# A change to a kernel

A Trainium2 kernel in raw Bass. Each change is traced through the code before it is run; then its result is given, and at the end why.

## The inputs

The reference program's inputs, by name, type and shape:

~~~text
x: float32 [256, 1024]
src: int32 [8192]
dst: int32 [8192]
L0_gnn_W_hh: float32 [2048, 1024]
L0_gnn_b_hh: float32 [1024]
L0_gnn_W_oo: float32 [2048, 1024]
L0_gnn_b_oo: float32 [1024]
L0_gnn_W_ho: float32 [2048, 1024]
L0_gnn_b_ho: float32 [1024]
L0_gnn_W_a: float32 [1024, 1]
L0_gnn_b_a: float32 [1]
L0_gnn_W_hn: float32 [2048, 1024]
L0_gnn_b_hn: float32 [1024]
L0_gnn_W_on: float32 [2048, 1024]
L0_gnn_b_on: float32 [1024]
L0_ffn_hasher_w: float32 [32, 1024]
L0_ffn_keys: float32 [256, 32]
L0_ffn_values_down: float32 [256, 1024, 32]
L0_ffn_values_up: float32 [256, 32, 1024]
L0_ffn_scale: float32 [1]
~~~

## The kernel

This version passes the check below. Parts that the changes do not touch are left out, as marked.

~~~python
# ... lines 1 to 4 stand in the diff
F32 = mybir.dt.float32
F32R = mybir.dt.float32r
BF16 = mybir.dt.bfloat16
F16 = mybir.dt.float16
I32 = mybir.dt.int32
U32 = mybir.dt.uint32
ACT = mybir.ActivationFunctionType
RMAX = bass.bass_isa.ReduceOp.max
P = 128
N = 256
NT = N // P
D = 1024
C = D // P
HALF = 512
# ... lines 19 to 25 left out
JT = ET - HEAD
# ... lines 27 to 32 left out
CHUNK = 4
# ... lines 34 to 48 left out
PD = 32
# ... lines 50 to 55 left out
PER = 12
# ... lines 57 to 61 left out
COLD = (XP - FIRST_COLD) // PER
PAIRS = (COLD + 1) // 2
SLOTS = 64
PERW = PER * PD
BLK = PERW // P
SMALL = PERW * C
RAWS = 4
BATCHES = (PAIRS + 1) // 2
# ... lines 70 to 72 left out
def gnn_ffn(nc, x, src, dst, W_hh, b_hh, W_oo, b_oo, W_ho, b_ho, W_a, b_a, W_hn, b_hn, W_on, b_on,
            hasher_w, keys, values_down, values_up, scale, out):
    ctx = ExitStack()
    with ctx:
        def sb(name, shape, dt=F32, where=ctx):
            return where.enter_context(nc.sbuf_tensor(name, shape, dt))
        def sem(name):
            return ctx.enter_context(nc.semaphore(name))
        with ExitStack() as beneath:
            below_first = sb("below_first", [P, SMALL], F32, beneath)
            sum_hi = sb("sum_hi", [P, D], F32R, beneath)[:]
            below_second = sb("below_second", [P, SMALL], F32, beneath)
            sum_lo = sb("sum_lo", [P, D], F32R, beneath)[:]
        raw = sb("raw", [P, 2, UNIT])
        whi = sb("whi", [P, 2, UNIT], F32R)
        wlo = sb("wlo", [P, 2, UNIT], F32R)
        with ExitStack() as beneath:
            ring = sb("ring", [P, 2, 4, P], F32R, beneath)
        with ExitStack() as beneath:
            keep = sb("keep", [P, 5, JT], F32, beneath)
# ... lines 93 to 99 stand in the diff
        iota = sb("iota", [P, N])
        iota16 = sb("iota16", [P, N], F16)
        small = sb("small", [P, 48])
        node, block_pos, rel_neg, spare, row_no, scale_b, ba_b = (
            small[:, a:b] for a, b in ((0, 2), (2, 6), (6, 7), (7, 8), (8, 9), (9, 10), (10, 11)))
        sel_ones = small[0:5, 11:12]
        ident = sb("ident", [P, P])
        ident16 = sb("ident16", [P, P], F16)
        ones16 = sb("ones16", [P, P], F16)
        below16 = sb("below16", [P, P], F16)
        stats = sb("stats", [P, NT, 2, 6])
        mv = sb("mv", [P, NT, 2])
        ln = sb("ln", [P, 5, NT])
        with ExitStack() as ordering:
            pick = sb("pick", [P, NT, COLD, SLOTS], F32R, ordering)
# ... lines 115 to 129 left out
            with ExitStack() as hot:
                gT_hi = sb("gT_hi", [P, 2 * PERW], F32R, hot)
                gT_lo = sb("gT_lo", [P, 2 * PERW], F32R, hot)
            packed_even = sb("packed_even", [P, 4 * PERW], F32R, ordering)
# ... lines 134 to 176 left out
                earlier = sb("earlier", [JT, NBK, JT], F16, sorting)
# ... lines 178 to 194 left out
        def node_hot(w, count=1):
            kept, at = ((node_first, w) if w < IN_NF else (node_tail, w - IN_NF) if w < WN - IN_RAW
                        else (node_last, w - (WN - IN_RAW)))
            some = kept[:, at:at + count, :]
            return some[:, 0, :] if count == 1 else some
# ... lines 200 to 237 left out
        cold_even = sb("cold_even", [P, C * 4 * 2 * SLOTS], F32R)
# ... lines 239 to 245 left out
        cold_route = sb("cold_route", [P, PAIRS, PER])
        cold_x = [part.rearrange("p (c j a s) -> p c j a s", c=C, j=4, a=2)
                  for part in (cold_even[:], nT[:].rearrange("p c n -> p (c n)")[:, 0:C * 4 * 2 * SLOTS])]
        packed = [g.rearrange("p (a b q s) -> p a b q s", a=2, b=BLK, q=3) for g in (packed_even[:, 0:6 * BLK * SLOTS], packed_odd[:])]
        last_hi, last_lo = (cold_even[:, k * D:(k + 1) * D] for k in range(2))
        before_silu, other_half = act_g[:, 1, 0:PERW], gw[:, 1, 0:PERW]
        rows_hi2, rows_lo2 = ([w[:, t, SMALL:UNIT].rearrange("p (c q) -> p c q", c=C) for t in range(NT)]
                              for w in (whi, wlo))
        ps = ctx.enter_context(nc.psum_tensor("ps", [P, 8 * HALF], F32))
        def bank(b, n=1):
            return ps[:, b * HALF:(b + n) * HALF]
# ... lines 257 to 380 left out
        put_ready = sem("put_ready")
        xhi_moved = sem("xhi_moved")
        xhi_ready = sem("xhi_ready")
        xlo_moved = sem("xlo_moved")
        xlo_ready = sem("xlo_ready")
        lo_across = sem("lo_across")
        down_added = sem("down_added")
# ... lines 388 to 401 left out
        def rows(w, half, quarter):
            v = w[half * D:(half + 1) * D, :].rearrange("(c p) n -> p c n", c=C)
            return v[:, 4 * quarter:4 * quarter + 4, :]
        unit_source = [rows(w, h, q) for w in (W_hh, W_oo, W_ho) for h in range(2) for q in range(2)]
        unit_source += [rows(w, h, q) for h in range(2) for w in (W_hn, W_on) for q in range(2)]
# ... lines 407 to 420 left out
        def sides(i):
            return range(min(2, COLD - 2 * i))
# ... lines 423 to 426 left out
        for i in range(PAIRS):
            units += [("down", 2 * i + a) for a in sides(i)]
            units += [("up", 2 * i - 2 + a) for a in sides(i - 1) if i]
        units += [("up", 2 * PAIRS - 2 + a) for a in sides(PAIRS - 1)]
# ... lines 431 to 438 left out
        def up_unit(i, a):
            return unit_no["up", 2 * i + a]
        def turn_of(n):
            return SLOT_W + 1 + n // 2
        def ring_half(t, n, j):
            if t is raw:
                flat = raw_ring[n % RAWS]
                if n in down_units:
                    return flat.rearrange("p (n c w) -> p c n w", n=PER, c=C)[:, 4 * j:4 * j + 4, :, :]
                return flat.rearrange("p (b h n) -> p b h n", b=BLK, h=2)[:, :, j, :]
            flat = t[:, n % 2, j * SMALL // 2:(j + 1) * SMALL // 2]
            return flat.rearrange("p (c n w) -> p c n w", c=4, n=PER) if n in down_units else\
                flat.rearrange("p (b n) -> p b n", b=BLK)
        def up_bank(i):
# ... lines 453 to 458 stand in the diff
            return aT[:, c, NH:NH + P] if t == 0 else aT[:, c, N:N + P]
        def rows_lo(aT, c, t):
            if t:
                return aT[:, c, N + P:N + 2 * P]
            return aT[:, c, 2 * N:2 * N + P]
        def all_lo_first(aT, cs=slice(0, C)):
            return aT[:, cs, 0:N].rearrange("p c (a n) -> p c a n", n=NH)[:, :, 0:4:3, :]
        def halves(cn):
            return cn.rearrange("p c (a n) -> p c a n", n=NH)
        def table_pieces(h, t):
            return (slice(0, HALF), slice(HALF, D)) if h and t else (slice(0, D),)
        def pieces_before(k, h, t, n):
# ... lines 471 to 473 left out
        def _(sp):
# ... lines 475 to 507 left out
            for n, (kind, k) in enumerate(units):
                first = TWINS * k + (HOTS * TWINS if kind in ("down", "up") else 0)
                twins = nc.values_load_multi_w_load_instructions(
                    by_rank[0:1, first:first + TWINS], engines=[sp.engine], min_val=0, max_val=XT - 1,
                    skip_runtime_bounds_check_because="a permutation of the pairs of experts, from counted comparisons")[1]
# ... lines 513 to 525 left out
            for n in range(2 * NT):
                t, cols = n % 2, slice((n // 2) * HALF, (n // 2 + 1) * HALF)
# ... lines 528 to 531 left out
        def _(pool):
# ... lines 533 to 636 left out
                                    allow_small_or_imprecise_dtypes=True))
            nc.gpsimd.tensor_scalar(tie_row[:, 0:FIXED], iota[:, 0:FIXED], -4096.0, 65536.0, ALU.mult, ALU.add)\
                .then_inc(consts, 1)
            nc.gpsimd.tensor_scalar(tie_row[:, FIXED:XT], iota[:, FIXED:XT], -1.0 / XT, float(XT - 1) / XT, ALU.mult,
                                    ALU.add).then_inc(consts, 1)
            def choose(pair):
                for j in (2 * pair + a for a in sides(pair)):
                    for t in range(NT):
                        last = nc.gpsimd.tensor_scalar(pick[:, t, j, :], iota16[:, 1:SLOTS + 1], taken[:, t, j:j + 1], None,
                                                       ALU.is_equal)
                last.then_inc(pick_ready, 1)
            def rows_rest(t):
# ... lines 649 to 658 stand in the diff
            for t in range(NT):
                pool.wait_ge(norm_ready, NT + t + 1)
                nc.gpsimd.tensor_tensor(xt[:, t, :], xt[:, t, :], nf[:, t, :], ALU.add).then_inc(x3_ready, 1)
            last_hot = hot_up_unit(HOTS - 1)
            pool.wait_ge(x3_ready, NT)
            pool.wait_ge(used[last_hot % 2], 2 * turn_of(last_hot) + 2)
            for i in range(2):
                for part in range(2):
                    last = nc.gpsimd.tensor_scalar(packed[i][:, part, :, 1, :],
                                                   iota[:, 0:SLOTS].unsqueeze(1).to_broadcast([P, BLK, SLOTS]),
                                                   0.0, None, ALU.mult)
            last.then_inc(zeros_ready, 1)
        @block.scalar
        def _(act):
# ... lines 673 to 679 left out
            def turn_hi(k, t):
                act.wait_ge(turned, NT * k + t + 1)
                to = (NH, N)[t] if k == 0 else t * P
                nc.scalar.activation(nT[:, :, to:to + P], turned_cn[k][t], ACT.Copy).then_inc(turned_hi, 1)
            def hi(s, n, first=False, down=False, parts=(0, 1)):
                for j in parts:
# ... lines 686 to 688 left out
                    nc.scalar.activation(half(whi, s, j, down), half(raw, s, j, down), ACT.Copy)\
                        .then_inc(hi_ready[s], 1)
            root(1, 0, NT)
            for t in range(NT):
                act.wait_ge(norm_ready, t + 1)
                nc.scalar.activation(nf_hi[:, t, :], nf[:, t, :], ACT.Copy).then_inc(nfhi_ready, 1)
            def feature_hi(h):
                act.wait_ge(feat_done, h + 1)
                nc.scalar.activation(feat_hi[:, C * h:C * h + C, :].rearrange("p c e -> p (c e)"),
                                     bank(4 + 2 * h, 2), ACT.Copy).then_inc(feathi_ready, 1)
# ... lines 699 to 706 left out
            nc.scalar.activation(bias_hi[:], bias[:], ACT.Copy).then_inc(bias_ready, 1)
            hi(1, 1)
            hi(0, 2)
            def table_hi(k, h, tiles=range(NT)):
                for t in tiles:
# ... lines 712 to 714 left out
                    for n, cols in enumerate(table_pieces(h, t)):
# ... lines 716 to 719 left out
                        for q in (2 * t, 2 * t + 1):
                            at = STACK_HI[q]
                            nc.scalar.activation((tab_src, tab_dst)[h][at:at + NH, STACK_BLOCK[q], cols],
                                                 bank(4 * h + 2 * t, 2)[at:at + NH, cols], ACT.Copy).then_inc(tabhi_ready, 1)
            def rank_rows():
                act.wait_ge(ranked, 1)
                for k in range(2):
                    last = nc.scalar.activation(place[:, 8 * k:8 * k + 8, :].rearrange("p k j -> p (k j)"),
                                                bank(6 + k)[:, 0:8 * JT], ACT.Copy)
                nc.scalar.activation(total[:], bank(7)[:, HALF - NBK:HALF], ACT.Copy).then_inc(rank_out, 1)
            def destination_columns(n):
# ... lines 731 to 733 left out
                first, count = CHUNK * n, min(CHUNK, JT - CHUNK * n)
                if n:
                    act.wait_ge(dstcol_ready, n)
                for j in range(first, first + count):
# ... lines 738 to 741 left out
                for j in range(first, first + count):
# ... lines 743 to 823 left out
            nc.scalar.activation(ex_16[:], ex[:], ACT.Copy).then_inc(ex_ready, 1)
# ... lines 825 to 834 left out
            for b in range(4):
                nc.scalar.activation(pT[(b % 2) * NH:(b % 2) * NH + NH, b // 2, :].rearrange("p (k n) -> p k n", k=4),
                                     pairs_hl(b)[:, :, 0, :], ACT.Copy).then_inc(pT_hi, 1)
            for j in range(2):
                act.wait_ge(zn_ready, j + 1)
                cs = slice(4 * j, 4 * j + 4)
                nc.scalar.activation(zT[:, cs, NH:NH + P], high_cn[:, cs, 0:P], ACT.Copy)
                nc.scalar.activation(zT[:, cs, N:N + P], high_cn[:, cs, P:N], ACT.Copy).then_inc(zhi_ready, 1)
# ... lines 843 to 846 left out
            nc.scalar.activation(fold[0:NH, :], bank(0, 2)[NH:P, :], ACT.Copy).then_inc(fold_ready, 1)
# ... lines 848 to 850 left out
            nc.scalar.activation(fold[NH:P, :], bank(4, 2)[0:NH, :], ACT.Copy).then_inc(fold_ready, 1)
# ... lines 852 to 866 left out
            def ring_hi(n, parts=(0, 1)):
                for j in parts:
                    act.wait_ge(raw_loaded[n % RAWS], 16 * TWINS * (n // RAWS + 1))
                    act.wait_ge(used[n % 2], 2 * turn_of(n) + (j - 1))
                    nc.scalar.activation(ring_half(whi, n, j), ring_half(raw, n, j), ACT.Copy)\
                        .then_inc(hi_ready[n % 2], 1)
            def rows_part(t):
                act.wait_ge(used[t], 2 * (SLOT_W + 1))
                nc.scalar.activation(rows_hi2[t], nf[:, t, :].rearrange("p (q c) -> p c q", c=C), ACT.Copy)\
                    .then_inc(rowshi_ready, 1)
            def hot_silu(u):
                n = hot_down_unit(u)
                act.wait_ge(used[n % 2], 2 * turn_of(n) + 2)
                nc.scalar.activation(act_g[:, :, 0:PERW], bank(4, 2).rearrange("p (t n) -> p t n", t=NT)[:, :, 0:PERW],
                                     ACT.Silu).then_inc(silu_ready, 1)
            def send_across(i, a):
                n = down_unit(i, a)
                act.wait_ge(used[n % 2], 2 * turn_of(n) + 2)
                to, other = (slice(a * SLOTS, (a + 1) * SLOTS), slice((1 - a) * SLOTS, (2 - a) * SLOTS))
                nc.scalar.activation(other_half[to, :], bank(4 + a)[other, 0:PERW], ACT.Copy).then_inc(lo_across, 1)
            def cold_silu(i):
                rows = slice(0, len(sides(i)) * SLOTS)
                act.wait_ge(down_added, 2 * i + len(sides(i)))
                nc.scalar.activation(act_g[rows, 0, 0:PERW], before_silu[rows, :], ACT.Silu).then_inc(silu_ready, 1)
            def gT_hi_part(g, to, turned_cols):
                act.wait_ge(gT_done, g + 1)
                nc.scalar.activation(to, turned_cols, ACT.Copy).then_inc(gThi_ready, 1)
            def cold_gT_hi(i):
                act.wait_ge(gT_done, 1 + HOTS + i + 1)
                some = slice(0, len(sides(i)))
                nc.scalar.activation(packed[i % 2][:, 0, :, 0:3:2, :][:, :, some, :],
                                     bank(4)[:, 0:PERW].rearrange("p (b t s) -> p b t s", b=BLK, t=2)[:, :, some, :],
                                     ACT.Copy).then_inc(gThi_ready, 1)
            def x_hi_part(b, step):
                act.wait_ge(xhi_moved, 4 * b + step + 1)
                js = slice(0, cold_tiles(b))
                nc.scalar.activation(cold_x[b % 2][:, 2 * step:2 * step + 2, js, 0, :],
                                     bank(4).rearrange("p (c j s) -> p c j s", c=2, j=4)[:, :, js, :], ACT.Copy)\
                    .then_inc(xhi_ready, 1)
            def put_part(i):
                act.wait_ge(put_turned, i + 1)
# ... lines 908 to 914 stand in the diff
                nc.scalar.activation(sums_of(i)[0][:, h * HALF:(h + 1) * HALF], bank(up_bank(i) + h), ACT.Copy)\
                    .then_inc(sumhi_ready, 1)
            rows_part(0)
            gT_hi_part(0, gT_first_hi[:].rearrange("p b n -> p (b n)"), bank(6, 2))
            ring_hi(0)
            ring_hi(1)
            rows_part(1)
            ring_hi(2, (0,))
            hot_silu(0)
            ring_hi(2, (1,))
            gT_hi_part(1, gT_hi[:], bank(6, 2)[:, 0:2 * PERW])
            ring_hi(3, (0,))
            hot_silu(1)
            ring_hi(3, (1,))
            ring_hi(4, (0,))
            gT_hi_part(2, gT_hi[:], bank(6, 2)[:, 0:2 * PERW])
            ring_hi(4, (1,))
            ring_hi(5, (0,))
            hot_silu(2)
            ring_hi(5, (1,))
            ring_hi(6, (0,))
            gT_hi_part(3, gT_hi[:], bank(6, 2)[:, 0:2 * PERW])
            ring_hi(6, (1,))
            x_hi_part(0, 0)
            x_hi_part(0, 1)
            ring_hi(7, (0,))
            x_hi_part(0, 2)
            x_hi_part(0, 3)
            ring_hi(7, (1,))
# ... lines 944 to 979 stand in the diff
                sum_hi_part(PAIRS - 1, h)
        @block.vector
        def _(dve):
            links = [0]
            def link(ins):
                links[0] += 1
                ins.then_inc(chain, 1)
                dve.wait_ge(chain, links[0])
            def lo(s, n, down=False, parts=(0, 1)):
                for j in parts:
                    dve.wait_ge(hi_ready[s], 2 * n + (j + 1))
# ... lines 991 to 993 left out
            def layer_norm(k, tiles, meanwhile=None):
                for t in tiles:
                    if k == 1:
                        dve.wait_ge(x_loaded[t], 16)
                    for j in range(2):
                        last = nc.vector.bn_stats(stats[:, t, j, :], xt[:, t, j * HALF:(j + 1) * HALF])
# ... lines 1000 to 1063 left out
            def bucket_counts():
                dve.wait_ge(counted, 1)
                link(nc.vector.tensor_copy(count16[:], bank(7)[0:JT, HALF - 2 * NBK:HALF - NBK]))
# ... lines 1067 to 1069 left out
            def places():
# ... lines 1071 to 1075 left out
                for n, step in enumerate((1, 2, 4, 8)):
                    now = windows[:, n % 2, :]
                    nc.vector.tensor_copy(now[:, 0:step], before[:, 0:step])
                    link(nc.vector.tensor_tensor(now[:, step:NBK], before[:, step:NBK], before[:, 0:NBK - step], ALU.add))
# ... lines 1080 to 1257 left out
            for some, at in ((slice(0, NH), 4), (slice(NH, WN), 5)):
                count = some.stop - some.start
                last = nc.vector.tensor_tensor(
                    block_peak[:, some, :].rearrange("p w (b k) -> p w b k", k=2),
                    bank(at)[:, 0:8 * count].rearrange("p (w b k) -> p w b k", b=4, k=2),
                    in_block[:, some, :].unsqueeze(3).to_broadcast([P, count, 4, 2]), ALU.mult)
# ... lines 1264 to 1428 left out
            def cold_weights(n):
                dve.wait_ge(weights_moved, n + 1)
                for a in range(2):
                    some = slice(4 * n, 4 if n == 0 else (COLD + 1 - a) // 2)
                    count = some.stop - some.start
                    rows = slice(a * SLOTS, (a + 1) * SLOTS)
                    last = nc.vector.tensor_copy(cold_route[rows, some, :],
                                                 bank(7)[rows, XP:XP + 2 * PER * count]
                                                 .rearrange("p (i a e) -> p i a e", a=2, e=PER)[:, :, a, :])
                last.then_inc(weights_ready, 1)
            def add_down(i, a):
                dve.wait_ge(lo_across, 2 * i + a + 1)
                rows = slice(a * SLOTS, (a + 1) * SLOTS)
                nc.vector.tensor_tensor(before_silu[rows, :], bank(4 + a)[rows, 0:PERW], other_half[rows, :], ALU.add)\
                    .then_inc(down_added, 1)
            def interleaved(rows, t):
                return [g[rows, t, 0:PERW].rearrange(order, b=BLK, k=2, m=2)
# ... lines 1446 to 1456 left out
            def weigh(g, count, first):
                dve.wait_ge(silu_ready, g + 1)
                for t in range(NT):
                    w = route[:, t, first:first + count].unsqueeze(2).to_broadcast([P, count, PD])
                    last = nc.vector.tensor_tensor(gw[:, t, 0:count * PD].rearrange("p (n w) -> p n w", n=count),
                                                   act_g[:, t, 0:count * PD].rearrange("p (n w) -> p n w", n=count), w,
                                                   ALU.mult)
                last.then_inc(gw_ready, 1)
            def cold_weigh(i):
                dve.wait_ge(silu_ready, 1 + HOTS + i + 1)
                count = len(sides(i)) * SLOTS
                to, of = interleaved(slice(0, count), 0)
                w = cold_route[0:count, i, :].rearrange("p (b m k) -> p m b k", b=BLK, m=2)
                for m in range(2):
                    last = nc.vector.tensor_tensor(to[:, m], of[:, m],
                                                   w[:, m].unsqueeze(3).to_broadcast([count, BLK, 2, PD]), ALU.mult)
# ... lines 1473 to 1476 left out
            def ring_lo(n, parts=(0, 1)):
                for j in parts:
                    dve.wait_ge(hi_ready[n % 2], 2 * turn_of(n) + j + 1)
                    nc.vector.tensor_tensor(ring_half(wlo, n, j), ring_half(raw, n, j), ring_half(whi, n, j).bitcast(F32),
                                            ALU.subtract).then_inc(lo_ready[n % 2], 1)
            def cold_gT_lo(i):
                dve.wait_ge(gThi_ready, 1 + HOTS + i + 1)
                some = slice(0, len(sides(i)))
                of_hi, of_lo = (packed[i % 2][:, part, :, 0:3:2, :][:, :, some, :] for part in range(2))
                nc.vector.tensor_tensor(of_lo, bank(4)[:, 0:PERW].rearrange("p (b t s) -> p b t s", b=BLK, t=2)[:, :, some, :],
                                        of_hi.bitcast(F32), ALU.subtract).then_inc(gTlo_ready, 1)
            def x_lo_part(b, step):
                dve.wait_ge(xlo_moved, 4 * b + step + 1)
                js = slice(0, cold_tiles(b))
                nc.vector.tensor_copy(cold_x[b % 2][:, 2 * step:2 * step + 2, js, 1, :],
                                      bank(5).rearrange("p (c j s) -> p c j s", c=2, j=4)[:, :, js, :]).then_inc(xlo_ready, 1)
            def sum_lo_part(i, h):
                dve.wait_ge(sumhi_ready, 2 * i + h + 1)
                cols = slice(h * HALF, (h + 1) * HALF)
# ... lines 1496 to 1506 left out
            ring_lo(0)
            slots_taken()
            ring_lo(1)
            hot_weigh(0)
            ring_lo(2)
            gT_lo_part(1, gT_lo[:], gT_hi[:], bank(6, 2)[:, 0:2 * PERW])
            ring_lo(3, (0,))
            hot_weigh(1)
            ring_lo(3, (1,))
            cold_weights(0)
            ring_lo(4, (0,))
            gT_lo_part(2, gT_lo[:], gT_hi[:], bank(6, 2)[:, 0:2 * PERW])
            ring_lo(4, (1,))
            ring_lo(5, (0,))
            hot_weigh(2)
            ring_lo(5, (1,))
            ring_lo(6, (0,))
            gT_lo_part(3, gT_lo[:], gT_hi[:], bank(6, 2)[:, 0:2 * PERW])
            ring_lo(6, (1,))
            x_lo_part(0, 0)
            x_lo_part(0, 1)
            ring_lo(7, (0,))
            x_lo_part(0, 2)
            x_lo_part(0, 3)
            ring_lo(7, (1,))
            for i in range(PAIRS):
                nxt = [up_unit(i, a) for a in sides(i)] if i == PAIRS - 1 else [down_unit(i + 1, a) for a in sides(i + 1)]
                if i == 0:
                    add_down(0, 0)
                    ring_lo(nxt[0], (0,))
                    add_down(0, 1)
                    cold_weigh(0)
                    ring_lo(nxt[0], (1,))
                    cold_gT_lo(0)
                    cold_weights(1)
                    x_lo_part(1, 0)
# ... lines 1543 to 1548 stand in the diff
                ring_lo(up_unit(i - 1, 0), (1,))
                if len(sides(i)) == 2:
# ... lines 1551 to 1566 stand in the diff
                sum_lo_part(PAIRS - 1, h)
            dve.wait_ge(x3_ready, NT)
            for n in range(2 * NT):
                t, cols = n % 2, slice((n // 2) * HALF, (n // 2 + 1) * HALF)
                dve.wait_ge(summed, n + 1)
                nc.vector.scalar_tensor_tensor(out=xt[:, t, cols], in0=bank(2 * t + n // 2), scalar=scale_b[:, 0:1],
                                               in1=xt[:, t, cols], op0=ALU.mult, op1=ALU.add).then_inc(out_ready, 1)
        @block.tensor
        def _(pe):
            def transpose(o, i):
                k = i.shape[0]
                return nc.tensor.transpose(o, i, ident[0:k, 0:k])
# ... lines 1579 to 1588 left out
            for n, pair in enumerate(((0, 2), (1, 3), (4, 6), (5, 7))):
                for parts, ready in ((nf_hi, nfhi_ready), (nf_lo, nflo_ready)):
                    for t in range(NT):
                        if n == 0:
                            pe.wait_ge(ready, t + 1)
                        for c in pair:
                            last = nc.tensor.matmul(ps[:, 4 * HALF + c * N:4 * HALF + (c + 1) * N],
# ... lines 1596 to 1606 left out
            def add_bias(o, rows, g, start=True, stop=False):
                cols = slice(g * HALF, (g + 1) * HALF)
                nc.tensor.matmul(o, rows, bias_hi[:, cols], start=start, stop=False)
                return nc.tensor.matmul(o, rows, bias_lo[:, cols], start=False, stop=stop)
            w_hi = [whi[:, s, :].rearrange("p (c n) -> p c n", c=4) for s in range(2)]
            w_lo = [wlo[:, s, :].rearrange("p (c n) -> p c n", c=4) for s in range(2)]
            def window_values(k, g, most):
                some = slice(g * REGS, min((g + 1) * REGS, WN))
                return nc.values_load_multi_w_load_instructions(
                    win_row[0:1, k, some], engines=[pe.engine], min_val=0, max_val=most,
                    skip_runtime_bounds_check_because="a count of 0 to 3 of comparisons, times a constant")[1]
            def gather(q, hot, a, b, first=False):
                for h in range(2):
                    if first and h:
                        pe.wait_ge(tablo_ready, 20)
                    nc.tensor.matmul(bank(q + h), hot[:, 0, :], src_rows[:, bass.ds(a + h * HALF, HALF)],
                                     start=True, stop=False)
                    last = nc.tensor.matmul(bank(q + h), hot[:, 1, :], dst_rows[:, bass.ds(b + h * HALF, HALF)],
                                            start=False, stop=True)
                last.then_inc(gathered, 1)
            def gather_head(i):
                q, oh = 2 * pair_of(i), ohx[:, i % 2, :, :]
                for side, tab in enumerate((tab_src, tab_dst)):
                    for n, b in enumerate(STACK_BLOCK):
                        for h in range(2):
                            if i == 1:
                                pe.wait_ge(tablo_ready, 4 * side + n + 1 + (2 * h if side and n > 1 else 0))
                            last = nc.tensor.matmul(bank(q + h), oh[:, 4 * side + b, :],
                                                    tab[:, b, h * HALF:(h + 1) * HALF],
                                                    start=side == 0 and n == 0, stop=side == 1 and n == 3)
                last.then_inc(gathered, 1)
            def count_buckets():
                pe.wait_ge(bucket_ready, 1)
                for k in range(NBK):
                    last = nc.tensor.matmul(bank(7)[0:JT, HALF - 2 * NBK + k:HALF - 2 * NBK + k + 1],
                                            in_bucket[:, k, :], ones16[:, 0:1], start=True, stop=True)
                last.then_inc(counted, 1)
            def rank_edges():
                pe.wait_ge(counts_ready, 1)
                nc.tensor.matmul(bank(7)[:, HALF - NBK:HALF], ones16[0:JT, :], count16[:], start=True, stop=True)
# ... lines 1647 to 1672 left out
            def between(k, h, c):
# ... lines 1674 to 1687 left out
            def project(k, h):
# ... lines 1689 to 1692 left out
                def add(c, t, gs=range(2)):
                    s, cc = c // 4, c % 4
                    for g in gs:
                        last = three(bank(4 * h + 2 * t + g), rows_hi(nT, c, t), rows_lo(nT, c, t),
                                     w_hi[s][:, cc, g * HALF:(g + 1) * HALF],
                                     w_lo[s][:, cc, g * HALF:(g + 1) * HALF],
# ... lines 1699 to 1704 left out
                for c in range(together):
# ... lines 1706 to 1712 left out
                    between(k, h, c)
# ... lines 1714 to 1731 left out
            for h in range(2):
                for s in range(2):
                    if h == 0:
                        pe.wait_ge(featlo_ready, s + 1)
                    for cc in range(4):
# ... lines 1737 to 1739 left out
                        for g in range(2):
                            last = three(bank(4 + g), feat_hi[:, 2 * c + h, :], feat_lo[:, 2 * c + h, :],
                                         w_hi[s][:, cc, g * HALF:(g + 1) * HALF],
                                         w_lo[s][:, cc, g * HALF:(g + 1) * HALF],
# ... lines 1744 to 1793 left out
            def node_bias(first_bank, k, rows=P, start=True):
                for g in range(2):
                    add_bias(bank(first_bank + g)[0:rows, :], sel[:, k, 0:rows], g, start=start)
            def unit_ready(u, j):
                pe.wait_ge(lo_ready[u % 2], 2 * (u // 2) + j + 1)
            def both_slice(first_bank, aT, at, u, k, start=False, stop=False):
# ... lines 1800 to 1802 left out
                for g in range(2):
                    for n, w in enumerate((w_hi, w_lo)):
                        last = nc.tensor.matmul(bank(first_bank + g), aT[:, c, at:at + P],
                                                w[s][:, c % 4, g * HALF:(g + 1) * HALF],
# ... lines 1807 to 1817 left out
            def last_tile(aT, u, stop=False, parts=(0, 1), consume=False):
                s = u % 2
                for j in parts:
                    unit_ready(u, j)
                    for c in (4 * s + 2 * j, 4 * s + 2 * j + 1):
                        for g in range(2):
                            last = three(bank(2 + g), rows_hi(aT, c, 1), rows_lo(aT, c, 1),
                                         w_hi[s][:, c % 4, g * HALF:(g + 1) * HALF],
                                         w_lo[s][:, c % 4, g * HALF:(g + 1) * HALF],
# ... lines 1827 to 1862 left out
            def own_group(u, j, k):
# ... lines 1864 to 1866 left out
                three(bank(2 + g), rows_hi(nT, c, 1), rows_lo(nT, c, 1), w_hi[s][:, c % 4, g * HALF:(g + 1) * HALF],
                      w_lo[s][:, c % 4, g * HALF:(g + 1) * HALF], start=False, stop=False)
# ... lines 1869 to 1913 left out
            t_hi = [slice(t * P, (t + 1) * P) for t in range(NT)]
            t_lo = [slice(N + t * P, N + (t + 1) * P) for t in range(NT)]
            def down_part(s, c, t):
                return three(bank(4 + t), nT[:, c, t_hi[t]], nT[:, c, t_lo[t]],
                             down_hi[s][:, c, :], down_lo[s][:, c, :], start=c == 0, stop=c == C - 1)
            def turn_static():
                pe.wait_ge(gw_ready, 1)
                for b in range(BLOCKS):
                    for t in range(NT):
                        last = transpose(ps[:, 6 * HALF + b * N + t * P:6 * HALF + b * N + (t + 1) * P],
                                         gw[:, t, b * P:(b + 1) * P])
                last.then_inc(gT_done, 1)
            def up_static():
                pe.wait_ge(gTlo_ready, 1)
                for b in range(BLOCKS):
                    if b % 2 == 0:
                        pe.wait_ge(lo_ready[1], 2 * SLOT_W + b // 2 + 1)
                    for t in range(NT):
                        for h in range(2):
                            last = three(bank(2 * t + h), gT_first_hi[:, b, t_hi[t]], gT_first_lo[:, b, t_hi[t]],
                                         w_hi[1][:, b, h * HALF:(h + 1) * HALF], w_lo[1][:, b, h * HALF:(h + 1) * HALF],
# ... lines 1935 to 1937 left out
            part_hi, part_lo = ([w[:, s, 0:SMALL].rearrange("p (k n) -> p k n", n=PERW) for s in range(2)]
                                for w in (whi, wlo))
            chunk_hi, chunk_lo = ([w[:, s, 0:SMALL].rearrange("p (k n) -> p k n", n=HALF) for s in range(2)]
# ... lines 1941 to 1944 left out
            def hot_down(u):
                n = hot_down_unit(u)
                for c in range(C):
                    if c % 4 == 0:
                        part_ready(n, c // 4)
                    for t in range(NT):
                        last = three(bank(4 + t)[:, 0:PERW], nT[:, c, t_hi[t]], nT[:, c, t_lo[t]],
# ... lines 1952 to 1954 left out
            def hot_turn(u):
                pe.wait_ge(gw_ready, 2 + u)
                for b in range(BLK):
                    for t in range(NT):
                        last = transpose(ps[:, 6 * HALF + b * N + t * P:6 * HALF + b * N + (t + 1) * P],
                                         gw[:, t, b * P:(b + 1) * P])
                last.then_inc(gT_done, 1)
            def hot_up(u, between=None):
                n = hot_up_unit(u)
                pe.wait_ge(gTlo_ready, 2 + u)
                for k in range(2 * BLK):
# ... lines 1966 to 1968 left out
                    for t in range(NT):
                        last = three(bank(2 * t + h), hot_hi[:, b, t_hi[t]], hot_lo[:, b, t_hi[t]],
# ... lines 1971 to 1973 left out
                    if between and k % 2 == 1:
                        between(k // 2)
            def move_rows(b, step, i=None):
                count, tiles = 4 * b + step, cold_tiles(b)
                if step == 0:
                    pe.wait_ge(pick_ready, min(2 * b + 2, PAIRS))
                for parts, to, moved, evacuated in ((rows_hi2, 4, xhi_moved, xhi_ready), (rows_lo2, 5, xlo_moved, xlo_ready)):
                    if count:
                        pe.wait_ge(evacuated, count)
                    for k in range(2):
                        for t in range(NT):
                            last = nc.tensor.matmul(bank(to)[:, k * N:k * N + tiles * SLOTS], parts[t][:, 2 * step + k, :],
                                                    pick[:, t, 4 * b:4 * b + tiles, :].rearrange("p j s -> p (j s)"),
                                                    start=t == 0, stop=t == NT - 1)
                    last.then_inc(moved, 1)
            def move_weights(n):
                some = range(4 * n, 4 if n == 0 else PAIRS)
                pe.wait_ge(pick_ready, some.stop)
                for i in some:
                    count = len(sides(i))
                    o = bank(7)[0:count * SLOTS, XP + (i - 4 * n) * 2 * PER:XP + ((i - 4 * n) * 2 + count) * PER]
                    for t in range(NT):
                        theirs = route[:, t, FIRST_COLD:XP].rearrange("p (e j k) -> p j e k", j=COLD, k=2)
                        last = nc.tensor.matmul(o, pick[:, t, 2 * i:2 * i + count, :].rearrange("p j s -> p (j s)").bitcast(F32),
# ... lines 1998 to 2004 stand in the diff
                                     .rearrange("p j s -> p (j s)").bitcast(F32))
# ... lines 2006 to 2012 stand in the diff
                        part_ready(n, c // 4)
                    rows = cold_x[i // 2 % 2][:, c, 2 * (i % 2) + a, :, :].rearrange("p a s -> p (a s)")
                    nc.tensor.matmul(bank(4 + a)[:, 0:PERW], rows, part_hi[n % 2][:, c, :], start=c == 0, stop=False)
                    last = nc.tensor.matmul(bank(4 + a)[:, 0:PERW], rows, part_lo[n % 2][:, c, :], start=False, stop=c == C - 1)
                    if c % 4 == 3:
                        last.then_inc(used[n % 2], 1)
            def cold_turn(i):
                pe.wait_ge(gw_ready, 1 + HOTS + i + 1)
                count = len(sides(i)) * SLOTS
# ... lines 2022 to 2028 stand in the diff
                    pe.wait_ge(zeros_ready, 1)
                for h in range(2):
                    part_ready(n, h)
                    o = bank(up_bank(i) + h)
                    for b in range(BLK):
                        g_hi, g_lo = (packed[i % 2][:, part, b, a:a + 2, :].rearrange("p q s -> p (q s)") for part in range(2))
# ... lines 2035 to 2047 stand in the diff
            pe.wait_ge(x2_ready, 1)
            for c in range(C):
                transpose(bank(0)[:, c * PD:(c + 1) * PD], hash_w[:].rearrange("w (q c) -> w c q", c=C)[:, c, :])
            for t in range(NT):
                last = transpose(bank(0)[0:2 * PD, XP + t * P:XP + (t + 1) * P], keys_n[:, t, :])
            last.then_inc(hash_turned, 1)
            pe.wait_ge(turned_hi, NT + 1)
            for c in range(C):
                if c % 4 == 0:
                    pe.wait_ge(hi_ready[0], 2 * SLOT_W + c // 4 + 1)
                nc.tensor.matmul(bank(4), nT[:, c, t_hi[0]], down_hi[0][:, c, :], start=c == 0, stop=False)
            for c in range(C):
# ... lines 2060 to 2063 left out
                nc.tensor.matmul(bank(4), nT[:, c, t_hi[0]], down_lo[0][:, c, :], start=False, stop=False)
# ... lines 2065 to 2112 left out
            pe.wait_ge(gTlo_ready, 2)
            move_weights(0)
            hot_up(0)
            pe.wait_ge(silu_ready, 3)
            pe.wait_ge(weights_ready, 1)
            hot_turn(1)
            hot_down(2)
            hot_up(1)
            pe.wait_ge(silu_ready, 4)
            hot_turn(2)
            pe.wait_ge(rowshi_ready, NT)
            pe.wait_ge(rowslo_ready, NT)
# ... lines 2125 to 2149 stand in the diff
            for h in range(2):
# ... lines 2151 to 2157 stand in the diff
_INS = ['x', 'src', 'dst', 'L0_gnn_W_hh', 'L0_gnn_b_hh', 'L0_gnn_W_oo', 'L0_gnn_b_oo', 'L0_gnn_W_ho', 'L0_gnn_b_ho',
        'L0_gnn_W_a', 'L0_gnn_b_a', 'L0_gnn_W_hn', 'L0_gnn_b_hn', 'L0_gnn_W_on', 'L0_gnn_b_on', 'L0_ffn_hasher_w',
        'L0_ffn_keys', 'L0_ffn_values_down', 'L0_ffn_values_up', 'L0_ffn_scale']
def kernel(**inputs):
    import numpy as _np
    import concourse.bacc as _bacc
    from concourse import mybir as _mybir
    from concourse.bass_utils import run_bass_kernel_spmd as _run
    nc = _bacc.Bacc("TRN2", target_bir_lowering=False, num_devices=1)
    arrays, args = {}, []
    for name in _INS:
        a = _np.ascontiguousarray(inputs[name])
# ... lines 2170 to 2175 left out
~~~

## The check

Each version is built for the chip and then run in the instruction-level simulator with its race detector on. The run must end, and the outputs must be finite and agree with the reference within bounds. A version can fail by a data race, a semaphore race, a deadlock, NaN or inf, wrong values, a read of memory that it has not written, or a refusal by the build. The simulator fills memory that was never written with NaN and refuses most reads of bytes that still belong to an earlier tile.

## Change 1, to the kernel above

~~~diff
--- before.py
+++ after.py
@@ -1,4 +1,5 @@
 from contextlib import ExitStack
+from functools import partial
 import concourse.bass as bass
 from concourse import mybir
 from concourse.alu_op_type import AluOpType as ALU
@@ -93,7 +94,7 @@
         xt = sb("xt", [P, NT, D])
         wa_b = xt[:, 1, :]
         with ExitStack() as beneath:
-            put = sb("put", [P, 2, N], F32R, beneath)
+            put = sb("put", [P, 3, N], F32R, beneath)
             packed_odd = sb("packed_odd", [P, 2 * BLK * 3 * SLOTS], F32R, beneath)
         nf = sb("nf", [P, NT, D])
         nT = sb("nT", [P, C, TURNED_OWN], F32R)
@@ -453,6 +454,10 @@
             return 4 if i == PAIRS - 1 else 6
         def sums_of(i):
             return (last_hi, last_lo) if i == PAIRS - 1 else (sum_hi, sum_lo)
+        def moves_of(i):
+            return ((0, 1, 2) if i % 2 == 0 else (3,)) if i < PAIRS - 1 else ()
+        def moved_by(i):
+            return min(4 + 2 * i + i % 2, 4 * BATCHES)
         def cold_tiles(b):
             return min(4, COLD - 4 * b)
         def rows_hi(aT, c, t):
@@ -649,10 +654,10 @@
                 pool.wait_ge(rowshi_ready, t + 1)
                 nc.gpsimd.tensor_tensor(rows_lo2[t], nf[:, t, :].rearrange("p (q c) -> p c q", c=C),
                                         rows_hi2[t].bitcast(F32), ALU.subtract).then_inc(rowslo_ready, 1)
-            rows_rest(0)
             pool.wait_ge(taken_ready, 1)
             choose(0)
             choose(1)
+            rows_rest(0)
             rows_rest(1)
             for pair in range(2, PAIRS):
                 choose(pair)
@@ -908,7 +913,7 @@
                 if i == 0:
                     act.wait_ge(x3_ready, NT)
                 rows = slice(0, len(sides(i)) * SLOTS)
-                nc.scalar.activation(put[rows, i % 2, :], bank(5)[rows, 0:N], ACT.Copy).then_inc(put_ready, 1)
+                nc.scalar.activation(put[rows, i % 3, :], bank(5)[rows, 0:N], ACT.Copy).then_inc(put_ready, 1)
             def sum_hi_part(i, h):
                 n = up_unit(i, sides(i)[-1])
                 act.wait_ge(used[n % 2], 2 * turn_of(n) + h + 1)
@@ -944,36 +949,39 @@
             for i in range(PAIRS):
                 nxt = [up_unit(i, a) for a in sides(i)] if i == PAIRS - 1 else [down_unit(i + 1, a) for a in sides(i + 1)]
                 if i == 0:
+                    put_part(0)
                     send_across(0, 0)
                     ring_hi(nxt[0], (0,))
                     send_across(0, 1)
                     cold_silu(0)
                     ring_hi(nxt[0], (1,))
-                    put_part(0)
                     cold_gT_hi(0)
                     x_hi_part(1, 0)
                     ring_hi(nxt[1], (0,))
                     x_hi_part(1, 1)
                     ring_hi(nxt[1], (1,))
+                    x_hi_part(1, 2)
                     continue
                 ring_hi(up_unit(i - 1, 0), (0,))
+                put_part(i)
                 send_across(i, 0)
                 ring_hi(up_unit(i - 1, 0), (1,))
                 ring_hi(up_unit(i - 1, 1), (0,))
                 if len(sides(i)) == 2:
                     send_across(i, 1)
                 cold_silu(i)
-                put_part(i)
+                ring_hi(up_unit(i - 1, 1), (1,))
                 cold_gT_hi(i)
-                ring_hi(up_unit(i - 1, 1), (1,))
+                if moves_of(i):
+                    x_hi_part(i // 2 + 1, moves_of(i)[0])
                 ring_hi(nxt[0], (0,))
-                if i < PAIRS - 1:
-                    x_hi_part(i // 2 + 1, 2 * (i % 2))
+                if len(moves_of(i)) > 1:
+                    x_hi_part(i // 2 + 1, 1)
                 ring_hi(nxt[0], (1,))
                 sum_hi_part(i - 1, 0)
                 sum_hi_part(i - 1, 1)
-                if i < PAIRS - 1:
-                    x_hi_part(i // 2 + 1, 2 * (i % 2) + 1)
+                if len(moves_of(i)) > 1:
+                    x_hi_part(i // 2 + 1, 2)
                 for n in nxt[1:]:
                     ring_hi(n)
             for h in range(2):
@@ -1543,6 +1551,7 @@
                     ring_lo(nxt[1], (0,))
                     x_lo_part(1, 1)
                     ring_lo(nxt[1], (1,))
+                    x_lo_part(1, 2)
                     continue
                 ring_lo(up_unit(i - 1, 0), (0,))
                 add_down(i, 0)
@@ -1551,16 +1560,18 @@
                     add_down(i, 1)
                 ring_lo(up_unit(i - 1, 1), (0,))
                 cold_weigh(i)
+                ring_lo(up_unit(i - 1, 1), (1,))
                 cold_gT_lo(i)
-                ring_lo(up_unit(i - 1, 1), (1,))
+                if moves_of(i):
+                    x_lo_part(i // 2 + 1, moves_of(i)[0])
                 ring_lo(nxt[0], (0,))
-                if i < PAIRS - 1:
-                    x_lo_part(i // 2 + 1, 2 * (i % 2))
+                if len(moves_of(i)) > 1:
+                    x_lo_part(i // 2 + 1, 1)
                 ring_lo(nxt[0], (1,))
                 sum_lo_part(i - 1, 0)
                 sum_lo_part(i - 1, 1)
-                if i < PAIRS - 1:
-                    x_lo_part(i // 2 + 1, 2 * (i % 2) + 1)
+                if len(moves_of(i)) > 1:
+                    x_lo_part(i // 2 + 1, 2)
                 for n in nxt[1:]:
                     ring_lo(n)
             for h in range(2):
@@ -1998,7 +2009,7 @@
                                                 theirs[:, 2 * i:2 * i + count, :, :], start=t == 0, stop=t == NT - 1)
                 last.then_inc(weights_moved, 1)
             def turn_picks(i):
-                pe.wait_ge(down_added, 2 * i + len(sides(i)))
+                pe.wait_ge(xlo_ready, moved_by(i))
                 count = len(sides(i)) * SLOTS
                 for t in range(NT):
                     last = transpose(bank(5)[0:count, t * P:(t + 1) * P], pick[:, t, 2 * i:2 * i + len(sides(i)), :]
@@ -2006,7 +2017,7 @@
                 last.then_inc(put_turned, 1)
             def cold_down(i, a):
                 n = down_unit(i, a)
-                pe.wait_ge((xhi_ready, xlo_ready)[a], min(4 + 2 * i, 4 * BATCHES))
+                pe.wait_ge((xhi_ready, xlo_ready)[a], moved_by(i))
                 pe.wait_ge(xlo_ready, 4 * (i // 2 + 1))
                 for c in range(C):
                     if c % 4 == 0:
@@ -2022,7 +2033,7 @@
                 for b in range(BLK):
                     last = transpose(bank(4)[:, b * P:b * P + count], gw[0:count, 0, b * P:(b + 1) * P])
                 last.then_inc(gT_done, 1)
-            def cold_up(i, a):
+            def cold_up(i, a, between=()):
                 n = up_unit(i, a)
                 pe.wait_ge(gTlo_ready, 1 + HOTS + i + 1)
                 if i == 0:
@@ -2035,13 +2046,16 @@
                         last = three(o, g_hi, g_lo, chunk_hi[n % 2][:, h * BLK + b, :], chunk_lo[n % 2][:, h * BLK + b, :],
                                      start=a == 0 and b == 0, stop=a == sides(i)[-1] and b == BLK - 1)
                     last.then_inc(used[n % 2], 1)
+                    if h == 0:
+                        for work in between:
+                            work()
             def scatter(i):
                 pe.wait_ge(put_ready, i + 1)
                 for rows, ready in zip(sums_of(i), (sumhi_ready, sumlo_ready)):
                     for h in range(2):
                         pe.wait_ge(ready, 2 * i + h + 1)
                         for t in range(NT):
-                            nc.tensor.matmul(bank(2 * t + h), put[:, i % 2, t_hi[t]], rows[:, h * HALF:(h + 1) * HALF],
+                            nc.tensor.matmul(bank(2 * t + h), put[:, i % 3, t_hi[t]], rows[:, h * HALF:(h + 1) * HALF],
                                              start=False, stop=False)
             turn(1, 0)
             pe.wait_ge(hash_loaded, 48)
@@ -2125,25 +2139,26 @@
             move_rows(0, 0)
             hot_up(2, lambda b: move_rows(0, b + 1))
             for i in range(PAIRS):
+                turn_picks(i)
                 cold_down(i, 0)
                 if i >= 2:
                     scatter(i - 2)
                 if len(sides(i)) == 2:
+                    pe.wait_ge(put_ready, i + 1)
                     cold_down(i, 1)
                 if i:
                     cold_up(i - 1, 0)
                 else:
                     move_weights(1)
-                turn_picks(i)
                 cold_turn(i)
                 if i < PAIRS - 1:
                     pe.wait_ge(gTlo_ready, 1 + HOTS + i + 1)
-                    pe.wait_ge(put_ready, i + 1)
-                    move_rows(i // 2 + 1, 2 * (i % 2))
+                    move_rows(i // 2 + 1, moves_of(i)[0])
+                more = [partial(move_rows, i // 2 + 1, step) for step in moves_of(i)[1:2]]
                 if i:
-                    cold_up(i - 1, 1)
-                if i < PAIRS - 1:
-                    move_rows(i // 2 + 1, 2 * (i % 2) + 1)
+                    cold_up(i - 1, 1, more)
+                for step in moves_of(i)[1 if i == 0 else 2:]:
+                    move_rows(i // 2 + 1, step)
             pe.wait_ge(put_ready, PAIRS)
             cold_up(PAIRS - 1, 0)
             scatter(PAIRS - 2)
@@ -2151,7 +2166,7 @@
                 for rows, ready in ((last_hi, sumhi_ready), (last_lo, sumlo_ready)):
                     pe.wait_ge(ready, 2 * (PAIRS - 1) + h + 1)
                     for t in range(NT):
-                        last = nc.tensor.matmul(bank(2 * t + h), put[0:SLOTS, (PAIRS - 1) % 2, t_hi[t]],
+                        last = nc.tensor.matmul(bank(2 * t + h), put[0:SLOTS, (PAIRS - 1) % 3, t_hi[t]],
                                                 rows[0:SLOTS, h * HALF:(h + 1) * HALF], start=False, stop=rows is last_lo)
                         if rows is last_lo:
                             last.then_inc(summed, 1)
~~~

### Trace

1. Hunks in order.
- Import of `partial`.
- `put` goes from 2 to 3 slots of N F32R.
- New helpers `moves_of` and `moved_by`.
- Pool: `rows_rest(0)` moves behind `choose(0)`, `choose(1)`.
- ACT: `put[rows, i % 3]`; `put_part` moves to the front of each trip; the x parts follow `moves_of`; `ring_hi(up_unit(i - 1, 1), (1,))` precedes `cold_gT_hi`.
- DVE: the same reorder.
- PE: `turn_picks` waits on `xlo_ready` and leads the trip; `cold_down` waits on `moved_by(i)`; the `put_ready` wait precedes `cold_down(i, 1)`; `cold_up` takes work between its halves; `scatter` and the tail use `% 3`.

2. Constants. The definition of XP is omitted, but eight 32-column turns followed by 256 columns at XP in one 512-column bank put it at 256. BLK = 12*32/128 = 3. FIRST_COLD is left out; four static blocks (16 experts) and three hot groups of 12 suggest 52, hence COLD 17, PAIRS 9, BATCHES 5. The tail's `put[0:SLOTS, ...]` agrees with a one-sided last pair.

3. Does the larger `put` escape its cover? `put` and `packed_odd` are allocated in `beneath`, then `nf` takes the same place. `put` is 3*256*4 = 3072 bytes and `packed_odd` is 2*3*3*64*4 = 4608; the sum 7680 fits nf's 2*1024*4 = 8192. nT stays untouched. First write of `put` is `put_part(0)`, behind `act.wait_ge(x3_ready, NT)`, so Pool has finished reading nf. ACT's own nf reads in `rows_part` raise rowshi_ready, which Pool's `rows_rest` waits for before the x3 increments, so ACT's wait on x3_ready covers them too. `packed_odd`, now 1024 bytes further in, is first written by Pool after `pool.wait_ge(x3_ready, NT)`, and by `cold_gT_hi(1)` after trip 0. Both regions follow nf's death.

4. Can `put_part(0)`, now ahead of `send_across(0, 0)`, hang on x3_ready? Pool must pass taken_ready, both rowshi_ready counts, all chooses and norm_ready. `rows_part(0)`, `rows_part(1)` and `slots_taken()` all precede the pair loop on their engines. Pool's wait on `used[last_hot % 2]` comes after the x3 increments. No cycle.

5. Pool's swap: does choose(0) lose an ordering that `rowshi_ready >= 1` gave it, since pick lies over older memory? taken_ready comes from `slots_taken()`, behind `ring_lo(0)`, which waits for hi_ready of `ring_hi(0)`; ACT runs that after `rows_part(0)`. The rowshi event is implied by the wait that stays. In reverse, rowslo_ready is needed on the printed PE lines only before `move_rows(0, 0)`, long after; `slots_taken` precedes it. PE lines 2065 to 2112 are omitted.

6. Move schedule. i=0: batch 1 steps 0,1,2; i=1: batch 1 step 3; i=2: batch 2 steps 0,1,2; i=6: batch 4 steps 0,1,2; i=7: batch 4 step 3; i=8: none. Cumulative evacuations before trip i: 4, 7, 8, 11, 12, ..., 19, 20. `moved_by` gives 4, 7, 8, 11, 12, ..., 19, 20. ACT and DVE loops issue the same steps, with counters `4 * b + step + 1` rising by one. PE at i=0 takes `[1:]`, so steps 1 and 2; at i>0 step 1 is `[1:2]` inside `cold_up` and step 2 is `[2:]`. Nothing is skipped or doubled.

7. Bank 5. Before `turn_picks(i)`, its last writer is the preceding `move_rows` lo part, read by `x_lo_part`; `xlo_ready >= moved_by(i)` covers that read. The earlier down sum in it was read before gw_ready(i-1). `put_part(i)` then reads bank 5, and `cold_down(i, 1)` overwrites it only after `put_ready >= i + 1`. The later lo move is behind gTlo_ready, which follows both down_added events, so the removed wait there is replaced. At i=8 no second down exists; `pe.wait_ge(put_ready, PAIRS)` precedes `cold_up(8, 0)` on banks 4 and 5.

8. Bank 4. `cold_down(i, 0)` waits for xhi_ready at moved_by(i), the last reader. `cold_turn(i)` follows gw_ready, hence silu and both adds. The next move follows gTlo_ready. Bank 4 and bank 5 may be read by ACT and DVE respectively at once, but they are different banks, which the Trainium skill's PSUM page allows.

9. Put ring. `put_part(3)` overwrites slot 0, read by `scatter(0)`. That scatter is issued at trip 2; `put_part(3)` waits put_turned 4, signalled by trip 3's transposes. The Trainium skill's TensorE page states that matmuls complete in program order, so the reads are over. With two slots, slot i-2 would still be awaiting scatter(i-2). Last uses: pair 7 in slot 1, pair 8 in slot 2, matching the tail.

10. Picks: `turn_picks(4)` needs pair 4; batch 2 step 0 at trip 2 waited pick_ready 6. For i=8, batch 4 waited min(10, 9) = 9. For i=1, trip 0 waited 4. Covered.

11. cold_x reuse. Batch 2 goes to buffer 0 at trip 2, while batch 0 was read by pairs 0 and 1. Batch 1 goes into nT at trip 0, after the last hot_down. `cold_down(3, a)` needs xhi and xlo at 8 and waits 11. Moving step 2 one trip earlier keeps buffers apart. last_hi in buffer 0 is written only after the first half of `cold_up(8, 0)`, and pair 8's down read is before that.

12. Deadlock, trip 1. Units: D1 = 8,9; U0 = 10,11; D2 = 12,13. PE: turn_picks(1) (xlo 7, from DVE's added x_lo_part(1, 2)), then unit 8. ACT: `ring_hi(10, (0,))` needs unit 8's first half, then put_part(1), send_across. PE's put wait opens; unit 9 runs. Unit 10 is completed after send_across(1, 0), so `cold_up(0, 0)` runs. Unit 11's first half needs unit 9's; cold_weigh and cold_turn follow. Its second half now comes before cold_gT on both engines and needs only unit 9 fully used. No wait points forward.

13. Trip 2, with three moves. PE: move step 0, `cold_up(1, 1)` h=0, move step 1, h=1, move step 2. Step 1 needs step 0 evacuated; ACT and DVE do that straight after cold_gT. ACT then needs `cold_up(1, 0)` finished for the next unit, x step 1, and the sum halves: unit 15's used first half was incremented before the inserted work, and the second needs h=1, whose weights are ready. Step 2 needs only step 1 evacuated, ahead of the sums. Consistent. Trip 8 has empty tuples, guarded by `if moves_of(i)` and `if i < PAIRS - 1`.

14. Is the inserted move breaking an accumulation? It falls between h=0 on bank 6 and h=1 on bank 7, and touches banks 4 and 5. `used` is incremented by the cold_up matmul before `work()`. Bank 6 being read by sum_hi_part meanwhile has no PE writer. Banks 6 and 7 are rewritten at the next trip after `scatter(i - 2)` waited sumlo_ready.

15. Weighing. No fault appears. The riskiest new access is put_part(i) reading bank 5 before the second down, closed by `pe.wait_ge(put_ready, i + 1)`; next is the early wait on x3_ready, which Pool meets independently. Remaining doubt rests in omitted aliases of nf's tail and omitted PE lines. The forecast is a pass.

Verdict before the run: it passes the check (chance of passing: 88 in 100).

### Result

The version passed the check. It also gave the right result on a Trainium2 chip.

## Why change 1 passed

A near version failed with a data race:

~~~text
PsumBankConflict: PSUM bank conflict (core 0): Activation READ(ps) and the earlier PE WRITE(ps) both use PSUM bank 4, partitions 64-95, and nothing orders them: the earlier instruction is PE instruction #2067 and engine Activation is only synchronized with PE instructions through #2066.
Prior Instruction I-10257 :  PE Matmult wait:S[xlo_ready]>=4 out=[dt.float32@ps_set+2432:[[4096, 128], [1, 128]]] in=[dt.float32@ident_set:[[128, 128], [1, 128]], dt.float32@pick_set:[[2176, 128], [1, 128]]] start_tensor_calc=True stop_tensor_calc=True is_transpose=True tile_size=(128, 128) tile_position=(0, 0) 
[cut]
~~~

From that version to this one (the hunks that bear on the fault; 3 others are left out):

~~~diff
--- before.py
+++ after.py
@@ -914,7 +914,5 @@
                     act.wait_ge(x3_ready, NT)
                 rows = slice(0, len(sides(i)) * SLOTS)
-                nc.scalar.activation(put[rows, i % 2, :].rearrange("p (t n) -> p t n", t=NT),
-                                     bank(4, 2)[rows, :].rearrange("p (t n) -> p t n", t=NT)[:, :, PERW:HALF], ACT.Copy)\
-                    .then_inc(put_ready, 1)
+                nc.scalar.activation(put[rows, i % 3, :], bank(5)[rows, 0:N], ACT.Copy).then_inc(put_ready, 1)
             def sum_hi_part(i, h):
                 n = up_unit(i, sides(i)[-1])
@@ -952,6 +950,6 @@
                 nxt = [up_unit(i, a) for a in sides(i)] if i == PAIRS - 1 else [down_unit(i + 1, a) for a in sides(i + 1)]
                 if i == 0:
+                    put_part(0)
                     send_across(0, 0)
-                    put_part(0)
                     ring_hi(nxt[0], (0,))
                     send_across(0, 1)
@@ -966,6 +964,6 @@
                     continue
                 ring_hi(up_unit(i - 1, 0), (0,))
+                put_part(i)
                 send_across(i, 0)
-                put_part(i)
                 ring_hi(up_unit(i - 1, 0), (1,))
                 ring_hi(up_unit(i - 1, 1), (0,))
@@ -2015,5 +2013,5 @@
                 count = len(sides(i)) * SLOTS
                 for t in range(NT):
-                    last = transpose(bank(4 + t)[0:count, PERW:HALF], pick[:, t, 2 * i:2 * i + len(sides(i)), :]
+                    last = transpose(bank(5)[0:count, t * P:(t + 1) * P], pick[:, t, 2 * i:2 * i + len(sides(i)), :]
                                      .rearrange("p j s -> p (j s)").bitcast(F32))
                 last.then_inc(put_turned, 1)
@@ -2142,9 +2140,10 @@
             hot_up(2, lambda b: move_rows(0, b + 1))
             for i in range(PAIRS):
+                turn_picks(i)
                 cold_down(i, 0)
                 if i >= 2:
                     scatter(i - 2)
-                turn_picks(i)
                 if len(sides(i)) == 2:
+                    pe.wait_ge(put_ready, i + 1)
                     cold_down(i, 1)
                 if i:
~~~

The easiest place to break is the use of banks 4 and 5 by the pick transposes. The near version issued `cold_down(0, 0)`, then `turn_picks(0)` into `bank(4 + t)[0:count, PERW:HALF]`. The message's offset 2432 is 4*512 + 384: t = 0, bank 4, column PERW = 384. `xlo_ready>=4` is `moved_by(0)`, so this is trip 0. ACT's read is `send_across(0, 0)`: it takes partitions 64 to 127 of bank 4 and waits only on `used`, incremented by the last down matmul, just before the transpose; `put_part(0)` comes after it and waits on put_turned. Nothing ordered the later transpose with it. Other columns do not help: the PSUM page counts conflicts by bank and quadrant, and the message says the same.

Here `turn_picks(i)` comes first and writes `bank(5)[0:count, t * P:(t + 1) * P]`, so PE writes nothing in bank 4 between `cold_down(i, 0)` and `cold_turn(i)`, whose gw_ready wait follows both sends. In bank 5, `pe.wait_ge(xlo_ready, moved_by(i))` orders the transposes after DVE's evacuation, and `pe.wait_ge(put_ready, i + 1)` holds `cold_down(i, 1)` until `put_part(i)` has read. The earlier put needs a third slot, since scatter(i-2) is still outstanding.

The trace in hindsight. The forecast was right. Step 7 decided it, with the put_ready wait before the second down; step 9 closed the third slot. Step 1 is loose in one point: from trip 1 on, `ring_hi(up_unit(i - 1, 0), (0,))` still precedes `put_part(i)`, as step 12 has it. One gap: neither step 7 nor step 8 sets `send_across(i, 0)` against the transposes, the conflict the near version met; moving them to bank 5 removes it. Step 2 guessed COLD 17; the message's pick row of 2176 = 2*17*64 confirms it, hence PAIRS 9. Step 5 rests on the omitted body of `slots_taken()`, and steps 3 and 5 on omitted aliases; the pass settles these doubts for the simulator, and the chip run gave the right result.

To carry over. When PE work is moved next to matmuls whose bank another engine reads, check that the semaphore releasing that reader is not raised before the moved write to the same bank and quadrant, whatever columns each uses, unless that write itself waits for the read. When a buffer is filled earlier than before, recount its slots against the last outstanding reader.
